# LayerNorm, ReLU, max over first 25 neighbours, linear layer, residual

A Trainium2 kernel in raw Bass, and a series of changes to it. Each change is traced through the code, then its result is given.

The kernel handles 16 groups of 512 nodes; `groups` unrolls the first two and last four bodies on each engine and runs the rest in a `Fori` loop of two bodies per trip. `sp` loads `adj_i` and `xs` and stores `y`; the scalar and tensor engines turn the adjacency rows into `maskT` and number the neighbours of each 128-node chunk in `rank`. GpSimd and the vector engine compare `rank` with fixed levels to make one-hot picks, the tensor engine multiplies these with three bf16 parts of the normalised rows, and the vector engine folds the products into `agg` by maximum. Three picks per chunk are static, further ones run in counted loops, and rows with more than 25 neighbours are trimmed in `cut`. Every hand-over between engines is a semaphore count, and `x_in` counts the loads of `xs`.

## The reference

~~~python
import numpy as np
import jax
import jax.numpy as jnp
def _softmax(x, axis=-1):
    return jax.nn.softmax(x, axis=axis)
def _gelu(x):
    return jax.nn.gelu(x, approximate=True)
def _silu(x):
    return jax.nn.silu(x)
def _sigmoid(x):
    return jax.nn.sigmoid(x)
def _layernorm(x, axis=-1, eps=1e-05):
    m = jnp.mean(x, axis=axis, keepdims=True)
    v = jnp.var(x, axis=axis, keepdims=True)
    return (x - m) / jnp.sqrt(v + eps)
def _scatter_add(tgt, idx, src, axis=0):
    return tgt.at[idx].add(src)
def _segment_sum(src, seg, n):
    return jax.ops.segment_sum(src, seg, n)
kernel_name = 'mk_adj_preln_d1_adj_r2_308707'
def setup_inputs(seed: int=0):
    np.random.seed(seed)
    _w = jnp.asarray
    def _rec_inputs():
        import jax
        import jax.numpy as jnp
        _gk = jax.random.key(seed)
        x = -0.0005146 + 1 * jax.random.normal(jax.random.fold_in(_gk, 1), (8, 1024, 128), jnp.float32)
        _a = jax.random.bernoulli(jax.random.fold_in(_gk, 2), 0.00195312, (8, 1024, 1024))
        _a = jnp.logical_or(_a, jnp.swapaxes(_a, -1, -2))
        _a = jnp.logical_or(_a, jnp.eye(1024, dtype=bool))
        adj = _a.astype(jnp.int32)
        return (x, adj)
    x, adj = _rec_inputs()
    def _L0_gnn_setup():
        import jax, jax.numpy as jnp
        import numpy as np
        B, N, C, OUT, S = (4, 1024, 128, 128, 25)
        DENSITY = 0.008
        key = jax.random.key(seed)
        kA, kX, kW = jax.random.split(key, 3)
        A = jax.random.bernoulli(kA, DENSITY, (B, N, N)).astype(jnp.int32)
        X = jax.random.normal(kX, (B, N, C), dtype=jnp.float32)
        W = jax.random.normal(kW, (2 * C, OUT), dtype=jnp.float32) * np.float32(1.0 / np.sqrt(2 * C))
        b = jnp.zeros((OUT,), dtype=jnp.float32)
        return {'A': A, 'X': X, 'W': W, 'b': b}
    _L0_gnn_all = _L0_gnn_setup()
    _L0_gnn_in = {k: v for k, v in _L0_gnn_all.items() if k in ('W', 'b')}
    del _L0_gnn_all
    return {'x': x, 'adj': adj, 'L0_gnn_W': _L0_gnn_in['W'], 'L0_gnn_b': _L0_gnn_in['b']}
def reference(x, adj, L0_gnn_W, L0_gnn_b):
    import jax
    import jax.numpy as jnp
    def _L0_gnn_ref(A, X, W, b):
        import jax, jax.numpy as jnp
        import numpy as np
        B, N, C, OUT, S = (4, 1024, 128, 128, 25)
        DENSITY = 0.008
        mask = A != 0
        neg_inf = jnp.float32(-jnp.inf)
        pri = -jnp.arange(N, dtype=jnp.float32)
        scores = jnp.where(mask, pri, neg_inf)
        vals, idx = jax.lax.top_k(scores, S)
        valid = vals > neg_inf
        feats = jax.vmap(lambda x, i: x[i])(X, idx)
        feats = jnp.where(valid[..., None], feats, neg_inf)
        agg = feats.max(axis=2)
        degree = mask.sum(axis=-1)
        agg = jnp.where((degree <= S)[..., None], jnp.maximum(agg, 0.0), agg)
        h = jnp.concatenate([X, agg], axis=-1)
        out = jax.nn.relu(jnp.einsum('bnf,fo->bno', h, W) + b)
        return out
    h = jnp.maximum(_layernorm(x, axis=-1), 0.0)
    x = x + _L0_gnn_ref(adj, h, L0_gnn_W, L0_gnn_b)
    return x
_drawn_inputs = setup_inputs
def setup_inputs(seed=0):
    import zlib
    import numpy as np
    out = dict(_drawn_inputs(seed))
    spreads = {'L0_gnn_b': (0.0, 0.1)}
    factors = {}
    for name, (base, spread) in spreads.items():
        noise = np.random.default_rng([zlib.crc32(name.encode()), seed]).standard_normal(out[name].shape)
        drawn = base * np.exp(spread * noise) if base else spread * noise
        out[name] = jnp.asarray(drawn.astype(out[name].dtype))
    for name, factor in factors.items():
        out[name] = (out[name] * factor).astype(out[name].dtype)
    return out
~~~

## The kernel

This version passes the check below.

~~~python
import concourse.bass as bass
from concourse import mybir
from contextlib import ExitStack
F32 = mybir.dt.float32
BF16 = mybir.dt.bfloat16
I32 = mybir.dt.int32
ALU = mybir.AluOpType
ACT = mybir.ActivationFunctionType
AX = mybir.AxisListType
P = 128
EPS = 1e-5
KEEP = 25
STATIC = 3
AHEAD = 3
MARK = 128.0
CUT = -4096.0
SEL = 4
PARTS = 3
def gnn_layer(nc, x, adj, w, b, out):
    B, N, C = x.shape
    NQ = N // P
    NT = 4
    GN = NT * P
    G = B * N // GN
    adj_g = adj.rearrange("b (g t p) m -> p (b g) t m", t=NT, p=P)
    x_g = x.rearrange("b (g t p) c -> p (b g) t c", t=NT, p=P)
    out_g = out.rearrange("b (g t p) c -> p (b g) t c", t=NT, p=P)
    ctx = ExitStack()
    with ctx:
        def sb(name, shape, dt):
            return ctx.enter_context(nc.sbuf_tensor(name, shape, dt))
        def pb(name, shape, dt):
            return ctx.enter_context(nc.psum_tensor(name, shape, dt))
        def sem(name):
            return ctx.enter_context(nc.semaphore(name))
        adj_i = sb("adj_i", [P, 2, NT, N], I32)
        adj_a = sb("adj_a", [P, 2, NT, N], BF16)
        maskT = sb("maskT", [P, 2, NQ, GN], BF16)
        rank = sb("rank", [P, 2, NQ, GN], BF16)
        pick = sb("pick", [P, 2, STATIC, GN], BF16)
        pick_more = sb("pick_more", [P, SEL, GN], BF16)
        xs = sb("xs", [P, G, NT, C], F32)
        h32 = sb("h32", [P, 2, NT, C], F32)
        hpart = sb("hpart", [P, 2, 2, PARTS, NT, C], BF16)
        hrest = sb("hrest", [P, NT, C], F32)
        hT = sb("hT", [P, 2, GN], F32)
        agg = sb("agg", [P, 2, GN], F32)
        y = sb("y", [P, 2, NT, C], F32)
        stats = sb("stats", [P, NT, 6], F32)
        mv = sb("mv", [P, NT, 2], F32)
        std = sb("std", [P, NT], F32)
        rstd = sb("rstd", [P, NT], F32)
        nmr = sb("nmr", [P, NT], F32)
        eps_t = sb("eps_t", [P, 1], F32)
        w_t = sb("w_t", [P, 2, C], F32)
        b_t = sb("b_t", [1, C], F32)
        ones_row = sb("ones_row", [1, P], F32)
        id_b = sb("id_b", [P, P], BF16)
        id_f = sb("id_f", [P, P], F32)
        tri_rank = sb("tri_rank", [P, P], BF16)
        tri_cut = sb("tri_cut", [P, P], BF16)
        ones_b = sb("ones_b", [P, P], BF16)
        count_w = sb("count_w", [P, NQ, NQ + 1], BF16)
        level_f = sb("level_f", [P, P], F32)
        most = sb("most", [NQ + 1, 1], F32)
        more = sb("more", [1, 2, 32], I32)
        MORE, NEXT, LATE, LONG = 0, NQ, 2 * NQ, 3 * NQ
        got = [pb(f"got{j}", [P, GN], F32) for j in range(STATIC)]
        got_more = pb("got_more", [P, 2, GN], F32)
        flip = pb("flip", [P, GN], BF16)
        prefix = pb("prefix", [P, GN], F32)
        misc = pb("misc", [P, GN], F32)
        adj_in = [sem("adj_in0"), sem("adj_in1")]
        x_in = sem("x_in")
        w_in = sem("w_in")
        consts = sem("consts")
        consts_b = sem("consts_b")
        abs_done = sem("abs_done")
        flip_done = sem("flip_done")
        mask_done = sem("mask_done")
        prefix_done = sem("prefix_done")
        rank_done = sem("rank_done")
        pick_done = sem("pick_done")
        got_done = sem("got_done")
        max_done = sem("max_done")
        sel_done = sem("sel_done")
        more_got = sem("more_got")
        more_max = sem("more_max")
        agg_done = sem("agg_done")
        count_done = sem("count_done")
        most_done = sem("most_done")
        most_row = sem("most_row")
        more_done = sem("more_done")
        cut_prefix = sem("cut_prefix")
        cut_mask = sem("cut_mask")
        hT_psum = sem("hT_psum")
        hT_done = sem("hT_done")
        fin_done = sem("fin_done")
        y_done = sem("y_done")
        out_st = [sem("out_st0"), sem("out_st1")]
        passed = sem("passed")
        ln = sem("ln")
        std_done = sem("std_done")
        h_done = sem("h_done")
        split = sem("split")
        LN_OPS = 2 * NT + 2
        CONSTS = 6
        block = ctx.enter_context(nc.Block())
        def wait(eng, s, v):
            if not isinstance(v, int) or v > 0:
                eng.wait_ge(s, v)
        def wait_apart(eng, s, v):
            wait(eng, s, v)
            if not isinstance(v, int):
                eng.sem_inc(passed, 1)
        def groups(eng, body):
            for k in (0, 1):
                body(k, k % 2, (k // 2) % 2, k)
            with eng.Fori(1, G // 2 - 2) as i:
                for par in (0, 1):
                    body(2 * i + par, par, i % 2, None)
            for k in range(G - 4, G):
                body(k, k % 2, (k // 2) % 2, k)
        scratch = {}
        def again(eng, value, least, most_):
            if isinstance(value, int):
                return value
            if (eng, least) not in scratch:
                scratch[eng, least] = eng.alloc_register(f"again{least}")
            eng.reg_mov(scratch[eng, least], value)
            return eng.snap(scratch[eng, least], min_val=least, max_val=most_)
        def ahead(fixed, n):
            return fixed is None or fixed + n < G
        @block.sync
        def _(sp):
            def load_adj(g, par):
                wait(sp, abs_done, NT * (g - 1))
                sp.dma_start(adj_i[:, par, :, :], adj_g[:, bass.ds(g, 1), :, :].rearrange("p g t m -> p (g t) m")).then_inc(adj_in[par], 16)
            def load_x(g):
                sp.wait_ge(x_in, 16 * (g - 3))
                sp.dma_start(xs[:, bass.ds(g, 1), :, :].rearrange("p g t c -> p (g t) c"),
                             x_g[:, bass.ds(g, 1), :, :].rearrange("p g t c -> p (g t) c")).then_inc(x_in, 16)
            sp.dma_start(xs[:, 0:4, :, :], x_g[:, 0:4, :, :]).then_inc(x_in, 16)
            load_adj(0, 0)
            load_adj(1, 1)
            sp.dma_start(w_t[:, :, :], w.rearrange("(two p) o -> p two o", p=P)).then_inc(w_in, 16)
            sp.dma_start(b_t[0:1, :], b.rearrange("(one o) -> one o", one=1)).then_inc(w_in, 16)
            load_adj(2, 0)
            load_adj(3, 1)
            def body(k, par, bp, fixed):
                if ahead(fixed, 4):
                    load_adj(k + 4, par)
                    load_x(k + 4)
                if fixed is None or fixed > 0:
                    sp.wait_ge(y_done, k)
                    sp.dma_start(out_g[:, bass.ds(k - 1, 1), :, :].rearrange("p g t c -> p (g t) c"), y[:, 1 - par, :, :]).then_inc(out_st[1 - par], 16)
            groups(sp, body)
            sp.wait_ge(y_done, G)
            sp.dma_start(out_g[:, G - 1, :, :], y[:, (G - 1) % 2, :, :]).then_inc(out_st[(G - 1) % 2], 16)
            for par in (0, 1):
                sp.wait_ge(out_st[par], 8 * G)
        @block.gpsimd
        def _(pool):
            g = nc.gpsimd
            g.memset(id_b[:], 0.0).then_inc(consts_b, 1)
            g.memset(tri_rank[:], 0.0).then_inc(consts_b, 1)
            g.memset(tri_cut[:], 0.0).then_inc(consts_b, 1)
            g.memset(id_f[:], 0.0).then_inc(consts_b, 1)
            g.memset(count_w[:], 0.0).then_inc(consts_b, 1)
            pool.wait_ge(consts_b, 5)
            for t, v in ((id_b, 1.0), (tri_rank, MARK), (tri_cut, CUT), (id_f, 1.0)):
                g.affine_select(out=t[:], in_=t[:], compare_op=ALU.not_equal, fill=v, base=0,
                                pattern=[[-1, P]], channel_multiplier=1).then_inc(consts_b, 1)
            for q in range(NQ):
                g.memset(count_w[:, q, q:q + 1], 1.0)
                last = g.memset(count_w[:, q, NQ:NQ + 1], 1.0)
            last.then_inc(consts_b, 1)
            pool.wait_ge(consts_b, 10)
            for t in (tri_rank, tri_cut):
                g.affine_select(out=t[:], in_=t[:], compare_op=ALU.is_ge, fill=1.0, base=0,
                                pattern=[[-1, P]], channel_multiplier=1).then_inc(consts, 1)
            g.memset(ones_b[:], 1.0).then_inc(consts, 1)
            g.memset(ones_row[:], 1.0).then_inc(consts, 1)
            g.memset(eps_t[:], EPS).then_inc(consts, 1)
            g.iota(level_f[:], pattern=[[1, P]], base=int(MARK) + STATIC, channel_multiplier=0,
                   allow_small_or_imprecise_dtypes=True).then_inc(consts, 1)
            def body(group, par, bp, fixed):
                k = again(pool, group, 2, G - 5)
                for q in range(NQ):
                    k = again(pool, group, 2, G - 5)
                    wait_apart(pool, rank_done, NQ * k + q + 1)
                    for j in range(STATIC):
                        wait_apart(pool, got_done, STATIC * (NQ * k + q - 2) + j + 1)
                        g.tensor_scalar(pick[:, q % 2, j, :], rank[:, par, q, :], MARK + j, None,
                                        ALU.is_equal).then_inc(pick_done, 1)
            groups(pool, body)
        @block.scalar
        def _(act):
            def absolute(g, par, t):
                act.wait_ge(adj_in[par], 16 * ((g - par) // 2 + 1) if isinstance(g, int) else 8 * (g - par) + 16)
                wait(act, flip_done, NQ * (g - 1))
                nc.scalar.activation(adj_a[:, par, t, :], adj_i[:, par, t, :], ACT.Abs).then_inc(abs_done, 1)
            def mask(g, par, q):
                act.wait_ge(flip_done, NQ * g + q + 1)
                wait(act, prefix_done, NQ * (g - 1))
                nc.scalar.activation(maskT[:, par, q, :], flip[:], ACT.Sign).then_inc(mask_done, 1)
            def ranks(g, par, q):
                act.wait_ge(prefix_done, NQ * g + q + 1)
                wait(act, pick_done, STATIC * NQ * (g - 1))
                wait(act, agg_done, g - 1)
                nc.scalar.copy(rank[:, par, q, :], prefix[:]).then_inc(rank_done, 1)
            def deviation(g):
                act.wait_ge(ln, LN_OPS * g + 2 * NT)
                nc.scalar.activation(std[:], mv[:, :, 1], ACT.Sqrt, bias=eps_t[:, 0:1]).then_inc(std_done, 1)
            def normalise(g, par, g_x):
                act.wait_ge(ln, LN_OPS * (g + 1))
                wait(act, hT_psum, g - 1)
                for t in range(NT):
                    nc.scalar.activation(h32[:, par, t, :], xs[:, bass.ds(g_x, 1), t, :].rearrange("p g c -> p (g c)"), ACT.Relu,
                                         bias=nmr[:, t:t + 1], scale=rstd[:, t:t + 1]).then_inc(h_done, 1)
            for t in range(NT):
                absolute(0, 0, t)
            for g in (0, 1):
                if g == 0:
                    act.wait_ge(consts, CONSTS)
                deviation(g)
                normalise(g, g, g)
            for q in range(NQ):
                mask(0, 0, q)
                if q < NT:
                    absolute(1, 1, q)
            for q in range(NQ):
                ranks(0, 0, q)
                mask(1, 1, q)
                if q < NT:
                    absolute(2, 0, q)
            def body(group, par, bp, fixed):
                k = again(act, group, 2, G - 5)
                for q in range(NQ):
                    k = again(act, group, 2, G - 5)
                    if q >= NQ // 2 and ahead(fixed, 1):
                        ranks(k + 1, 1 - par, 2 * q - NQ)
                    if q == 5 and ahead(fixed, 2):
                        deviation(k + 2)
                    if ahead(fixed, 2):
                        mask(k + 2, par, q)
                    if q < NT and ahead(fixed, 3):
                        absolute(k + 3, 1 - par, q)
                    if q >= NQ // 2 and ahead(fixed, 1):
                        ranks(k + 1, 1 - par, 2 * q - NQ + 1)
                    if q == 6 and ahead(fixed, 2):
                        normalise(k + 2, par, k + 2)
            groups(act, body)
        @block.tensor
        def _(pe):
            pe.sem_inc(more_got, SEL)
            further = pe.alloc_register("pe_further")
            pe.reg_mov(further, 0)
            cuts = pe.alloc_register("pe_cuts")
            pe.reg_mov(cuts, 0)
            counts = [pe.alloc_register(f"pe_more{q}") for q in range(NQ)]
            cut_flag = pe.alloc_register("pe_cut_flag")
            def transpose(g, par, q):
                pe.wait_ge(abs_done, NT * (g + 1))
                wait(pe, mask_done, NQ * g + q)
                for t in range(NT):
                    last = nc.tensor.transpose(flip[:, t * P:(t + 1) * P],
                                               adj_a[:, par, t, q * P:(q + 1) * P], id_b[:])
                last.then_inc(flip_done, 1)
            def number(g, par, q):
                pe.wait_ge(mask_done, NQ * g + q + 1)
                wait(pe, rank_done, NQ * g + q)
                nc.tensor.matmul(prefix[:], tri_rank[:], maskT[:, par, q, :], start=True, stop=True).then_inc(prefix_done, 1)
            def count(g, par):
                pe.wait_ge(mask_done, NQ * (g + 1))
                wait(pe, hT_done, g - 1)
                for q in range(NQ):
                    last = nc.tensor.matmul(misc[0:NQ + 1, :], count_w[:, q, :], maskT[:, par, q, :],
                                            start=(q == 0), stop=(q == NQ - 1))
                last.then_inc(count_done, 1)
            def count_row(g):
                wait_apart(pe, most_done, g + 1)
                nc.tensor.matmul(misc[0:1, 0:NQ + 1], most[:, 0:1], id_f[0:NQ + 1, 0:NQ + 1],
                                 start=True, stop=True).then_inc(most_row, 1)
            def cut(g, par):
                pe.wait_ge(more_done, 4 * (g + 1))
                wait_apart(pe, rank_done, NQ * g)
                pe.reg_load(cut_flag, more[0:1, par, LONG:LONG + 1])
                with pe.If(pe.snap(cut_flag, min_val=0, max_val=N)):
                    done = pe.snap(cuts, min_val=0, max_val=NQ * G)
                    for n, q in enumerate(range(NQ - 1, -1, -1)):
                        if n:
                            pe.wait_ge(cut_mask, done + n)
                        for before in range(q):
                            nc.tensor.matmul(prefix[:], ones_b[:], maskT[:, par, before, :], start=(before == 0), stop=False)
                        nc.tensor.matmul(prefix[:], tri_cut[:], maskT[:, par, q, :], start=(q == 0), stop=True).then_inc(cut_prefix, 1)
                    pe.wait_ge(cut_mask, done + NQ)
                    pe.reg_add(cuts, cuts, NQ)
                pe.nop()
            def load_counts(g, par):
                wait_apart(pe, more_done, 4 * (g + 1))
                pe.load(counts, more[0:1, par, MORE:MORE + NQ])
            def product(dst, hp, onehot, sem_):
                for part in range(PARTS):
                    last = nc.tensor.matmul(dst, hp[part], onehot, start=(part == 0), stop=(part == PARTS - 1))
                last.then_inc(sem_, 1)
            def gather(k, par, hp, q):
                for j in range(STATIC):
                    item = STATIC * (NQ * k + q) + j
                    pe.wait_ge(pick_done, item + 1)
                    wait(pe, max_done, item + 1 - STATIC)
                    product(got[j][:], hp, pick[:, q % 2, j, :], got_done)
                n = pe.snap(counts[q], min_val=0, max_val=P - STATIC)
                with pe.If(n):
                    with pe.Fori(0, n):
                        d = pe.snap(further, min_val=0, max_val=G * NQ * P)
                        pe.wait_ge(sel_done, d + 1)
                        pe.wait_ge(more_max, d + 1)
                        product(got_more[:, bass.ds(d % 2, 1), :], hp, pick_more[:, bass.ds(d % SEL, 1), :], more_got)
                        pe.reg_add(further, further, 1)
                    pe.nop()
            def turn_h(g, par):
                pe.wait_ge(h_done, NT * (g + 1))
                wait(pe, y_done, g)
                pe.wait_ge(more_done, 4 * (g + 1))
                for t in range(NT):
                    last = nc.tensor.transpose(misc[:, t * P:(t + 1) * P], h32[:, par, t, :], id_f[:])
                last.then_inc(hT_psum, 1)
            def finish(g, par):
                pe.wait_ge(agg_done, g + 1)
                pe.wait_ge(hT_done, g + 1)
                if isinstance(g, int) and g == 0:
                    pe.wait_ge(w_in, 32)
                for t in range(NT):
                    o = misc[:, t * P:(t + 1) * P]
                    nc.tensor.matmul(o, hT[:, par, t * P:(t + 1) * P], w_t[:, 0, :], start=True, stop=False)
                    nc.tensor.matmul(o, agg[:, par, t * P:(t + 1) * P], w_t[:, 1, :], start=False, stop=False)
                    last = nc.tensor.matmul(o, ones_row[0:1, :], b_t[0:1, :], start=False, stop=True)
                last.then_inc(fin_done, 1)
            pe.wait_ge(consts, CONSTS)
            for q in range(NQ):
                transpose(0, 0, q)
            count(0, 0)
            count_row(0)
            cut(0, 0)
            for q in range(NQ):
                number(0, 0, q)
                transpose(1, 1, q)
            def body(group, par, bp, fixed):
                k = again(pe, group, 2, G - 5)
                def parts(q):
                    if isinstance(bp, int):
                        return [hpart[:, bp, q // NT, part, q % NT, :] for part in range(PARTS)]
                    now = bass.ds(again(pe, bp, 0, 1), 1)
                    return [hpart[:, now, q // NT, part, q % NT, :].rearrange("p b c -> p (b c)") for part in range(PARTS)]
                load_counts(k, par)
                pe.wait_ge(split, 4 * (k - par + 2))
                for q in range(NQ):
                    k = again(pe, group, 2, G - 5)
                    if q >= NQ // 2 and ahead(fixed, 1):
                        number(k + 1, 1 - par, 2 * q - NQ)
                    gather(k, par, parts(q), q)
                    if ahead(fixed, 2):
                        transpose(k + 2, par, q)
                    if q >= NQ // 2 and ahead(fixed, 1):
                        number(k + 1, 1 - par, 2 * q - NQ + 1)
                    if q == 0 and ahead(fixed, 1):
                        count(k + 1, 1 - par)
                    if q == 1 and ahead(fixed, 1):
                        count_row(k + 1)
                    if q == 2 and (fixed is None or fixed > 0):
                        if ahead(fixed, 1):
                            pe.wait_ge(more_done, 4 * (k + 2))
                        finish(k - 1, 1 - par)
                    if q == 3:
                        turn_h(k, par)
                        if ahead(fixed, 1):
                            cut(k + 1, 1 - par)
            groups(pe, body)
            finish(G - 1, (G - 1) % 2)
        @block.vector
        def _(dve):
            v = nc.vector
            dve.sem_inc(more_max, 2)
            sel = dve.alloc_register("dve_sel")
            dve.reg_mov(sel, 0)
            further = dve.alloc_register("dve_further")
            dve.reg_mov(further, 0)
            cuts = dve.alloc_register("dve_cuts")
            dve.reg_mov(cuts, 0)
            soon = [dve.alloc_register(f"dve_next{q}") for q in range(NQ)]
            late = [dve.alloc_register(f"dve_late{q}") for q in range(NQ)]
            cut_flag = dve.alloc_register("dve_cut_flag")
            def moments(g, g_x):
                dve.wait_ge(x_in, 16 * (max(g, 3) - 2) if isinstance(g, int) else 16 * (g - 2))
                for t in range(NT):
                    v.bn_stats(stats[:, t, :], xs[:, bass.ds(g_x, 1), t, :].rearrange("p g c -> p (g c)")).then_inc(ln, 1)
                for t in range(NT):
                    wait_apart(dve, ln, LN_OPS * g + t + 1)
                    v.bn_aggr(mv[:, t, :], stats[:, t, :]).then_inc(ln, 1)
            def scale_bias(g):
                dve.wait_ge(std_done, g + 1)
                wait(dve, h_done, NT * g)
                v.reciprocal(rstd[:], std[:]).then_inc(ln, 1)
                dve.wait_ge(ln, LN_OPS * g + 2 * NT + 1)
                v.scalar_tensor_tensor(nmr[:], mv[:, :, 0], -1.0, rstd[:], ALU.mult, ALU.mult).then_inc(ln, 1)
            def split_h(g, par, bp):
                dve.wait_ge(h_done, NT * (g + 1))
                src = h32[:, par, :, :]
                def part(n):
                    if isinstance(bp, int):
                        return hpart[:, bp, par, n, :, :]
                    return hpart[:, bass.ds(bp, 1), par, n, :, :].rearrange("p b t c -> p (b t) c")
                v.tensor_copy(part(0), src).then_inc(split, 1)
                dve.wait_ge(split, 4 * g + 1)
                v.tensor_tensor(hrest[:], src, part(0), ALU.subtract).then_inc(split, 1)
                dve.wait_ge(split, 4 * g + 2)
                v.tensor_copy(part(1), hrest[:]).then_inc(split, 1)
                dve.wait_ge(split, 4 * g + 3)
                v.tensor_tensor(part(2), hrest[:], part(1), ALU.subtract).then_inc(split, 1)
            def most_of(g):
                dve.wait_ge(count_done, g + 1)
                v.reduce_max(most[:, 0:1], misc[0:NQ + 1, :], AX.X).then_inc(most_done, 1)
            def loop_counts(g, par):
                dve.wait_ge(most_row, g + 1)
                m = more[0:1, par, :]
                v.tensor_scalar(m[:, MORE:MORE + NQ], misc[0:1, 0:NQ], float(-STATIC), 0.0, ALU.add, ALU.max).then_inc(more_done, 1)
                v.tensor_scalar(m[:, LONG:LONG + 1], misc[0:1, NQ:NQ + 1], float(-KEEP), 0.0, ALU.add, ALU.max).then_inc(more_done, 1)
                dve.wait_ge(more_done, 4 * g + 1)
                v.tensor_scalar(m[:, NEXT:NEXT + NQ], m[:, MORE:MORE + NQ], float(AHEAD), None, ALU.min).then_inc(more_done, 1)
                v.tensor_scalar(m[:, LATE:LATE + NQ], m[:, MORE:MORE + NQ], float(-AHEAD), 0.0, ALU.add, ALU.max).then_inc(more_done, 1)
            def cut(g, par):
                wait_apart(dve, more_done, 4 * (g + 1))
                dve.reg_load(cut_flag, more[0:1, par, LONG:LONG + 1])
                with dve.If(dve.snap(cut_flag, min_val=0, max_val=N)):
                    done = dve.snap(cuts, min_val=0, max_val=NQ * G)
                    for n, q in enumerate(range(NQ - 1, -1, -1)):
                        dve.wait_ge(cut_prefix, done + n + 1)
                        v.tensor_scalar(maskT[:, par, q, :], prefix[:], CUT + KEEP - 1, None, ALU.is_le).then_inc(cut_mask, 1)
                    dve.reg_add(cuts, cuts, NQ)
                dve.nop()
            def load_counts(g, par):
                wait_apart(dve, more_done, 4 * (g + 1))
                dve.load(soon, more[0:1, par, NEXT:NEXT + NQ])
                dve.load(late, more[0:1, par, LATE:LATE + NQ])
            def select(par, q, level):
                s = dve.snap(sel, min_val=0, max_val=G * NQ * P)
                dve.wait_ge(more_got, s + 1)
                v.tensor_scalar(pick_more[:, bass.ds(s % SEL, 1), :], rank[:, par, q:q + 1, :],
                                level_f[:, bass.ds(level, 1)], None, ALU.is_equal).then_inc(sel_done, 1)
                dve.reg_add(sel, sel, 1)
            def fold(par):
                d = dve.snap(further, min_val=0, max_val=G * NQ * P)
                dve.wait_ge(more_got, d + 1 + SEL)
                dve.wait_ge(more_max, d + 2)
                v.tensor_tensor(agg[:, par:par + 1, :], agg[:, par:par + 1, :], got_more[:, bass.ds(d % 2, 1), :],
                                ALU.max).then_inc(more_max, 1)
                dve.reg_add(further, further, 1)
            def maxima(k, par, q):
                n = dve.snap(soon[q], min_val=0, max_val=AHEAD)
                with dve.If(n):
                    wait_apart(dve, rank_done, NQ * k + q + 1)
                    with dve.Fori(0, n) as j:
                        select(par, q, j)
                    dve.nop()
                for j in range(STATIC):
                    item = STATIC * (NQ * k + q) + j
                    dve.wait_ge(got_done, item + 1)
                    if q == 0 and j == 0:
                        v.tensor_scalar(agg[:, par, :], got[j][:], 0.0, None, ALU.max).then_inc(max_done, 1)
                        continue
                    dve.wait_ge(max_done, item)
                    if j == 0:
                        dve.wait_ge(more_max, dve.snap(further, min_val=0, max_val=G * NQ * P) + 2)
                    v.tensor_tensor(agg[:, par, :], agg[:, par, :], got[j][:], ALU.max).then_inc(max_done, 1)
                with dve.If(n):
                    wait_apart(dve, max_done, STATIC * (NQ * k + q + 1))
                    with dve.Fori(0, n):
                        fold(par)
                    dve.nop()
                r = dve.snap(late[q], min_val=0, max_val=P - STATIC - AHEAD)
                with dve.If(r):
                    with dve.Fori(0, r) as j:
                        select(par, q, j + AHEAD)
                        fold(par)
                    dve.nop()
            def turned_h(g, par):
                dve.wait_ge(hT_psum, g + 1)
                v.tensor_copy(hT[:, par, :], misc[:]).then_inc(hT_done, 1)
            def output(g, par, g_x):
                dve.wait_ge(fin_done, g + 1)
                if isinstance(g, int):
                    wait(dve, out_st[par], 16 * (g // 2))
                else:
                    dve.wait_ge(out_st[par], 8 * (g - par))
                v.scalar_tensor_tensor(y[:, par, :, :], misc[:].rearrange("p (t c) -> p t c", t=NT), 0.0,
                                       xs[:, bass.ds(g_x, 1), :, :].rearrange("p g t c -> p (g t) c"), ALU.max, ALU.add).then_inc(y_done, 1)
            for g in (0, 1):
                moments(g, g)
                scale_bias(g)
                split_h(g, g, 0)
            most_of(0)
            loop_counts(0, 0)
            cut(0, 0)
            def body(group, par, bp, fixed):
                k = again(dve, group, 2, G - 5)
                load_counts(k, par)
                for q in range(NQ):
                    k = again(dve, group, 2, G - 5)
                    maxima(k, par, q)
                    if q == 0 and ahead(fixed, 1):
                        most_of(k + 1)
                    if q == 1 and ahead(fixed, 1):
                        loop_counts(k + 1, 1 - par)
                    if q == 2 and (fixed is None or fixed > 0):
                        output(k - 1, 1 - par, k - 1)
                    if q == 3:
                        turned_h(k, par)
                        if ahead(fixed, 1):
                            cut(k + 1, 1 - par)
                    if ahead(fixed, 2):
                        if q == 4:
                            moments(k + 2, k + 2)
                        if q == 6:
                            scale_bias(k + 2)
                        if q == 7:
                            split_h(k + 2, par, 1 - bp)
                dve.wait_ge(max_done, STATIC * NQ * (k + 1))
                dve.wait_ge(more_max, dve.snap(further, min_val=0, max_val=G * NQ * P) + 2)
                dve.sem_inc(agg_done, 1)
            groups(dve, body)
            output(G - 1, (G - 1) % 2, G - 1)
_INS = ['x', 'adj', 'L0_gnn_W', 'L0_gnn_b']
_OUTS = [((8, 1024, 128), 'float32')]
def kernel(**inputs):
    import numpy as _np
    import concourse.bacc as _bacc
    from concourse import mybir as _mybir
    from concourse.bass_utils import run_bass_kernel_spmd as _run
    nc = _bacc.Bacc("TRN2", target_bir_lowering=False, num_devices=1)
    arrays, args = {}, []
    for name in _INS:
        a = _np.ascontiguousarray(inputs[name])
        arrays[f"in_{name}_dram"] = a
        args.append(nc.dram_tensor(f"in_{name}_dram", a.shape, _mybir.dt.from_np(a.dtype), kind="ExternalInput").ap())
    for i, (shape, dtype) in enumerate(_OUTS):
        dt = _mybir.dt.from_np(_np.dtype(dtype))
        args.append(nc.dram_tensor(f"out_{i}_dram", shape, dt, kind="ExternalOutput").ap())
    gnn_layer(nc, *args)
    r = _run(nc, [arrays], core_ids=[0])
    got = tuple(r.results[0][f"out_{i}_dram"] for i in range(len(_OUTS)))
    return got[0]
~~~

## The check

Each version is built for the chip and then run in the instruction-level simulator with its race detector on. The run must end, and the outputs must be finite and agree with the reference within bounds. A version can fail by a data race (a PSUM bank conflict among them), a semaphore race, a deadlock, NaN or inf, wrong values, a read of memory that it has not written, or a refusal by the build. The simulator fills memory that was never written with NaN and refuses most reads of bytes that still belong to an earlier tile.

## Change 1, to the kernel above

~~~diff
--- before.py
+++ after.py
@@ -136,21 +136,22 @@
             def load_adj(g, par):
                 wait(sp, abs_done, NT * (g - 1))
                 sp.dma_start(adj_i[:, par, :, :], adj_g[:, bass.ds(g, 1), :, :].rearrange("p g t m -> p (g t) m")).then_inc(adj_in[par], 16)
-            def load_x(g):
-                sp.wait_ge(x_in, 16 * (g - 3))
-                sp.dma_start(xs[:, bass.ds(g, 1), :, :].rearrange("p g t c -> p (g t) c"),
-                             x_g[:, bass.ds(g, 1), :, :].rearrange("p g t c -> p (g t) c")).then_inc(x_in, 16)
-            sp.dma_start(xs[:, 0:4, :, :], x_g[:, 0:4, :, :]).then_inc(x_in, 16)
+            sp.dma_start(xs[:, 0:2, :, :], x_g[:, 0:2, :, :]).then_inc(x_in, 16)
             load_adj(0, 0)
             load_adj(1, 1)
             sp.dma_start(w_t[:, :, :], w.rearrange("(two p) o -> p two o", p=P)).then_inc(w_in, 16)
             sp.dma_start(b_t[0:1, :], b.rearrange("(one o) -> one o", one=1)).then_inc(w_in, 16)
-            load_adj(2, 0)
-            load_adj(3, 1)
+            sp.wait_ge(x_in, 16)
+            for g in range(2, G, 2):
+                if g > 2:
+                    sp.wait_ge(x_in, 8 * g - 16)
+                sp.dma_start(xs[:, g:g + 2, :, :], x_g[:, g:g + 2, :, :]).then_inc(x_in, 16)
+                if g == 2:
+                    load_adj(2, 0)
+                    load_adj(3, 1)
             def body(k, par, bp, fixed):
                 if ahead(fixed, 4):
                     load_adj(k + 4, par)
-                    load_x(k + 4)
                 if fixed is None or fixed > 0:
                     sp.wait_ge(y_done, k)
                     sp.dma_start(out_g[:, bass.ds(k - 1, 1), :, :].rearrange("p g t c -> p (g t) c"), y[:, 1 - par, :, :]).then_inc(out_st[1 - par], 16)
@@ -392,7 +393,10 @@
             late = [dve.alloc_register(f"dve_late{q}") for q in range(NQ)]
             cut_flag = dve.alloc_register("dve_cut_flag")
             def moments(g, g_x):
-                dve.wait_ge(x_in, 16 * (max(g, 3) - 2) if isinstance(g, int) else 16 * (g - 2))
+                if isinstance(g, int):
+                    dve.wait_ge(x_in, 16 * (g // 2 + 1))
+                else:
+                    dve.wait_ge(x_in, 8 * g + 16)
                 for t in range(NT):
                     v.bn_stats(stats[:, t, :], xs[:, bass.ds(g_x, 1), t, :].rearrange("p g c -> p (g c)")).then_inc(ln, 1)
                 for t in range(NT):
~~~

The change loads `xs` in pairs of groups, all issued before `sp`'s main loop, and gives `moments` new `x_in` counts to wait for. Two things are to be checked: whether each count of `x_in` that `sp` or `moments` waits for can be reached only by the loads it stands for, and whether `8 * g + 16` names a sound count for odd as well as even `g`.

Each load raises `x_in` by 16: groups 0 and 1 to 16, groups 2 and 3 to 32, groups 4 and 5 to 48. The load at `g = 4` stands behind `sp.wait_ge(x_in, 8 * g - 16)`, which is 16, a count that `sp.wait_ge(x_in, 16)` has already met. It can thus be in flight together with the load at `g = 2`. At `g = 6` `sp` waits for 32. By the DMA page of the Trainium skill a load's sixteen increments come from engines that finish independently, so eight from each pair bring 16 to 32. The wait can be met by either load. `moments(2)` waits for the same 32.

For even `g`, `8 * g + 16` is its pair's end: 48 at 4. Group 5 asks for 56, in the middle of the next pair. It is met later: `moments(5)` follows `output(2, ...)`, which waits for a store that `sp` issues behind its wait for 32.

Verdict: it fails with a semaphore race.

Result: the version failed with a semaphore race.

~~~text
SemaphoreRace: SP (I-66) waits for semaphore $102 x_in >= 32, which can be met by SP (I-58) (incremented it to 32) and also by SP (I-64) (incremented it to 48): on hardware the wait may pass after either.
~~~

## Change 2, to the kernel above

~~~diff
--- before.py
+++ after.py
@@ -67,7 +67,7 @@
         MORE, NEXT, LATE, LONG = 0, NQ, 2 * NQ, 3 * NQ
         got = [pb(f"got{j}", [P, GN], F32) for j in range(STATIC)]
         got_more = pb("got_more", [P, 2, GN], F32)
-        flip = pb("flip", [P, GN], BF16)
+        flip = pb("flip", [P, 2, GN], BF16)
         prefix = pb("prefix", [P, GN], F32)
         misc = pb("misc", [P, GN], F32)
         adj_in = [sem("adj_in0"), sem("adj_in1")]
@@ -136,21 +136,22 @@
             def load_adj(g, par):
                 wait(sp, abs_done, NT * (g - 1))
                 sp.dma_start(adj_i[:, par, :, :], adj_g[:, bass.ds(g, 1), :, :].rearrange("p g t m -> p (g t) m")).then_inc(adj_in[par], 16)
-            def load_x(g):
-                sp.wait_ge(x_in, 16 * (g - 3))
-                sp.dma_start(xs[:, bass.ds(g, 1), :, :].rearrange("p g t c -> p (g t) c"),
-                             x_g[:, bass.ds(g, 1), :, :].rearrange("p g t c -> p (g t) c")).then_inc(x_in, 16)
-            sp.dma_start(xs[:, 0:4, :, :], x_g[:, 0:4, :, :]).then_inc(x_in, 16)
+            sp.dma_start(xs[:, 0:2, :, :], x_g[:, 0:2, :, :]).then_inc(x_in, 16)
             load_adj(0, 0)
             load_adj(1, 1)
             sp.dma_start(w_t[:, :, :], w.rearrange("(two p) o -> p two o", p=P)).then_inc(w_in, 16)
             sp.dma_start(b_t[0:1, :], b.rearrange("(one o) -> one o", one=1)).then_inc(w_in, 16)
-            load_adj(2, 0)
-            load_adj(3, 1)
+            sp.wait_ge(x_in, 16)
+            for g in range(2, G, 2):
+                if g > 2:
+                    sp.wait_ge(x_in, 8 * g - 16)
+                sp.dma_start(xs[:, g:g + 2, :, :], x_g[:, g:g + 2, :, :]).then_inc(x_in, 16)
+                if g == 2:
+                    load_adj(2, 0)
+                    load_adj(3, 1)
             def body(k, par, bp, fixed):
                 if ahead(fixed, 4):
                     load_adj(k + 4, par)
-                    load_x(k + 4)
                 if fixed is None or fixed > 0:
                     sp.wait_ge(y_done, k)
                     sp.dma_start(out_g[:, bass.ds(k - 1, 1), :, :].rearrange("p g t c -> p (g t) c"), y[:, 1 - par, :, :]).then_inc(out_st[1 - par], 16)
@@ -203,7 +204,7 @@
             def mask(g, par, q):
                 act.wait_ge(flip_done, NQ * g + q + 1)
                 wait(act, prefix_done, NQ * (g - 1))
-                nc.scalar.activation(maskT[:, par, q, :], flip[:], ACT.Sign).then_inc(mask_done, 1)
+                nc.scalar.activation(maskT[:, par, q, :], flip[:, q % 2, :], ACT.Sign).then_inc(mask_done, 1)
             def ranks(g, par, q):
                 act.wait_ge(prefix_done, NQ * g + q + 1)
                 wait(act, pick_done, STATIC * NQ * (g - 1))
@@ -262,9 +263,9 @@
             cut_flag = pe.alloc_register("pe_cut_flag")
             def transpose(g, par, q):
                 pe.wait_ge(abs_done, NT * (g + 1))
-                wait(pe, mask_done, NQ * g + q)
+                wait(pe, mask_done, NQ * g + q - 1)
                 for t in range(NT):
-                    last = nc.tensor.transpose(flip[:, t * P:(t + 1) * P],
+                    last = nc.tensor.transpose(flip[:, q % 2, t * P:(t + 1) * P],
                                                adj_a[:, par, t, q * P:(q + 1) * P], id_b[:])
                 last.then_inc(flip_done, 1)
             def number(g, par, q):
@@ -392,7 +393,10 @@
             late = [dve.alloc_register(f"dve_late{q}") for q in range(NQ)]
             cut_flag = dve.alloc_register("dve_cut_flag")
             def moments(g, g_x):
-                dve.wait_ge(x_in, 16 * (max(g, 3) - 2) if isinstance(g, int) else 16 * (g - 2))
+                if isinstance(g, int):
+                    dve.wait_ge(x_in, 16 * (g // 2 + 1))
+                else:
+                    dve.wait_ge(x_in, 8 * g + 16)
                 for t in range(NT):
                     v.bn_stats(stats[:, t, :], xs[:, bass.ds(g_x, 1), t, :].rearrange("p g c -> p (g c)")).then_inc(ln, 1)
                 for t in range(NT):
~~~

The change loads `xs` in up-front pairs with new `x_in` waits, and splits `flip` into two halves so that `transpose` runs one step further ahead of `mask`. Two things are to be checked: whether `transpose` may write one half of `flip` while `mask` reads the other, and whether every `x_in` count waited for proves that the loads it stands for have landed.

`flip = pb("flip", [P, 2, GN], BF16)` takes 2 × 512 × 2 = 2048 bytes per partition. The three `got` tensors and `got_more` ahead of it fill five banks of 2048 bytes, so both halves of `flip` share the sixth. `transpose(0, 0, 0)` raises `flip_done` to 1, which lets `mask(0, 0, 0)` read half 0. `transpose(0, 0, 1)` waits for `NQ * g + q - 1`, which is 0 and is dropped by `wait`, so its four transposes write half 1 with nothing ordering them against that read. The PSUM page of the Trainium skill calls any two engines on one bank and quadrant at once a collision, disjoint bytes included. Here all 128 partitions collide, and the read can return wrong data.

On `x_in`, the load at `g = 4` waits only for 16, so it and the load at `g = 2` can both supply the 32 awaited at `g = 6`. That second fault comes later: `load_adj(3, 1)` stands ahead of the `g = 4` load and needs `abs_done` 8, whose last increment follows `mask(0, 0, 3)` on the scalar queue.

Verdict: it fails with a data race.

Result: the version failed with a data race.

~~~text
PsumBankConflict: PSUM bank conflict (core 0): Activation READ(flip) and the earlier PE WRITE(flip) both use PSUM bank 5, partitions 0-31, and nothing orders them: the earlier instruction is PE instruction #8 and engine Activation is only synchronized with PE instructions through #4. Two engines may not access one 2048-byte PSUM bank within the same 32-partition quadrant at the same time, reads included and whether or not their bytes overlap (here partitions 0-127 on PE and 0-127 on Activation): the bank is one single-ported RAM per partition and the hardware does not arbitrate. On trn2 the NEFF runs to completion and NRT reports TRAINIUM_NC_ERROR_TYPE_PSUM_COLLISION (NRT_EXEC_COMPLETED_WITH_ERR, code 1004), a colliding read can return corrupted data and a colliding Activation or DVE write is mostly dropped; measured for every pairing of a PE write, an Activation read or write and a DVE read or write in one block, clean across quadrants and across banks. Order the two with a semaphore wait, or put them on different banks. (neuron-cc's scheduler fences such pairs, in a pass concourse does not run; Tile serializes the accesses to each PSUM bank.)
[cut]
~~~

## Change 3, to the kernel above

~~~diff
--- before.py
+++ after.py
@@ -474,7 +474,7 @@
                         dve.wait_ge(more_max, dve.snap(further, min_val=0, max_val=G * NQ * P) + 2)
                     v.tensor_tensor(agg[:, par, :], agg[:, par, :], got[j][:], ALU.max).then_inc(max_done, 1)
                 with dve.If(n):
-                    wait_apart(dve, max_done, STATIC * (NQ * k + q + 1))
+                    dve.wait_ge(max_done, STATIC * (NQ * k + q + 1))
                     with dve.Fori(0, n):
                         fold(par)
                     dve.nop()
~~~

The change replaces one `wait_apart` on `max_done` in `maxima`, ahead of the `fold` loop, with a plain `wait_ge`, dropping the `passed` increment there. Two things are to be checked: whether the register-valued wait, now directly before `Fori`, still holds the first `fold` until the last static maximum is in `agg`, and whether nothing else depends on that increment of `passed`.

Each `maxima` call issues three static maxima, and each raises `max_done` by 1, so chunk `q` of group `k` ends at 24k + 3q + 3. The plain wait asks for `STATIC * (NQ * k + q + 1)`, the same number, and only the third maximum brings the count there. It stands in the vector engine's own stream ahead of `dve.Fori(0, n)`, so neither the loop's branch nor a `fold` inside it is taken up before the count is met. That matters because the VectorE page of the Trainium skill says program order alone does not make a same-engine read of a fresh result safe. Later trips are ordered inside `fold`: `dve.wait_ge(more_max, d + 2)` is met only when the previous `fold` has raised `more_max`.

The name `passed` stands in two lines: `passed = sem("passed")` creates it and `eng.sem_inc(passed, 1)` raises it. It is a count on its own, separate from `max_done`, which is waited for ahead of the loop, and from `more_max` and `more_got`, which are what `fold` waits for. One increment fewer per pass changes no value that a wait compares, so the order of reads and writes of `agg` stands.

Verdict: it passes the check.

Result: the version passed the check.

## Change 4, to the kernel above

~~~diff
--- before.py
+++ after.py
@@ -110,9 +110,9 @@
             if not isinstance(v, int) or v > 0:
                 eng.wait_ge(s, v)
         def wait_apart(eng, s, v):
+            if not isinstance(v, int):
+                eng.wait_ge(consts, CONSTS)
             wait(eng, s, v)
-            if not isinstance(v, int):
-                eng.sem_inc(passed, 1)
         def groups(eng, body):
             for k in (0, 1):
                 body(k, k % 2, (k // 2) % 2, k)
~~~

The change makes `wait_apart` put a wait on `consts` before each register-valued wait, in place of the increment of `passed` after it. Two things are to be checked: whether `consts` reaches `CONSTS` without needing any engine that now waits for it, and whether each register-valued wait, with no `sem_inc` behind it, still holds back the register load, loop or engine instruction that follows.

GpSimd raises `consts` six times before its `groups(pool, body)`: two `affine_select` calls, memsets of `ones_b`, `ones_row` and `eps_t`, and the `iota`. `CONSTS = 6`. Ahead of them it waits only on `consts_b`, for 5 after five memsets and for 10 after four more `affine_select` calls and the last `count_w` memset, all its own work. So `consts` reaches 6 with no other engine's help and stays there, and the new wait closes no circle through GpSimd, the tensor engine or the vector engine.

The register-valued wait still follows in the same stream, ahead of what it guards. In `load_counts` it is `more_done` at `4 * (g + 1)`: `loop_counts` raises that four times per group, so all fields of `more` are written before the register load. In `moments` it is `ln` at `LN_OPS * g + t + 1`, raised by the `bn_stats` whose output `bn_aggr` reads. In `maxima` it is `max_done` or `rank_done` ahead of `Fori`. Each count is compared before the engine takes up the next instruction, and `passed`, now only created, feeds no comparison.

Verdict: it passes the check.

Result: the version passed the check.

## Change 5, on top of change 3

~~~diff
--- before.py
+++ after.py
@@ -392,7 +392,10 @@
             late = [dve.alloc_register(f"dve_late{q}") for q in range(NQ)]
             cut_flag = dve.alloc_register("dve_cut_flag")
             def moments(g, g_x):
-                dve.wait_ge(x_in, 16 * (max(g, 3) - 2) if isinstance(g, int) else 16 * (g - 2))
+                if isinstance(g, int):
+                    dve.wait_ge(x_in, 16 * (g // 2 + 1))
+                else:
+                    dve.wait_ge(x_in, 8 * g + 16)
                 for t in range(NT):
                     v.bn_stats(stats[:, t, :], xs[:, bass.ds(g_x, 1), t, :].rearrange("p g c -> p (g c)")).then_inc(ln, 1)
                 for t in range(NT):
~~~

The change gives `moments` new `x_in` counts to wait for, while `load_x` still brings in one group of `xs` at a time after the first four. Two things are to be checked: whether the early counts, which ask for later loads, can be reached before `sp` needs anything from the vector engine, and whether the later counts guarantee that group `g` of `xs` has landed.

`load_x(4)` raises `x_in` to 32 and `load_x(5)` to 48, the counts that groups 2, 3 and 4 now ask for. In `sp`'s bodies 0 and 1 both are issued ahead of the first `sp.wait_ge(y_done, k)`. The `load_adj` calls in front need `abs_done` 12 and 16; the last comes from `absolute(3, 1, 3)`, behind `mask(2, 0, 3)` and `transpose(2, 0, 3)`, which need at most `maxima` of group 0 through `q = 3`. `moments(2)` stands at `q = 4`, so no circle closes.

In the loop, `8 * g + 16` gives 56 for group 5. Loads end at multiples of 16: `load_x(5)` at 48, `load_x(6)` at 64. Vector body 3 comes to this wait after `output(2)` has let `sp` go on to `load_x(8)`, and 56 falls part-way through the sixteen increments of `load_x(6)`. The count is no load's end: a semaphore race. A chip would be safe at this wait, because `load_x(6)` is issued only after 48. Past group 6 the count alone does not give this: group 7 asks for 72 where its load ends at 80, but `moments(7)` runs two bodies later.

Verdict: it fails with a semaphore race.

Result: the version failed with a semaphore race.

~~~text
SemaphoreRace: DVE (I-18543) waits for semaphore $102 x_in >= 56, which can be met by SP (I-105) (incremented it to 64) and also by SP (I-105) (incremented it to 64), SP (I-139) (incremented it to 80), SP (I-105) (incremented it to 96): on hardware the wait may pass after either.
~~~
